# A change to a kernel

A Trainium2 kernel in Tile for eight cores. Each change is traced through the code before it is run; then its result is given, and at the end why.

## The inputs

From the reference program:

~~~python
kernel_name = 'mk_seq_preln_d1_jaxref_r8_d3fe8d'
~~~

The reference program's inputs, by name, type and shape, before any split over the cores:

~~~text
L0_attn_x: bfloat16 [2, 2048, 128]
L0_attn_Wq: bfloat16 [128, 128]
L0_attn_bq: bfloat16 [128]
L0_attn_Wk: bfloat16 [128, 128]
L0_attn_bk: bfloat16 [128]
L0_attn_Wv: bfloat16 [128, 1024]
L0_attn_bv: bfloat16 [1024]
L0_attn_gamma: bfloat16 [128]
L0_attn_beta: bfloat16 [128]
L0_ffn_Wg: bfloat16 [128, 8]
L0_ffn_bg: bfloat16 [8]
L0_ffn_W0: bfloat16 [8, 128, 512]
L0_ffn_b0: bfloat16 [8, 512]
L0_ffn_W1: bfloat16 [8, 128, 512]
L0_ffn_b1: bfloat16 [8, 512]
L0_ffn_W2: bfloat16 [8, 512, 128]
L0_ffn_b2: bfloat16 [8, 128]
~~~

## The kernel

This version passes the check below.

~~~python
import numpy as np
import concourse.bass as bass
import concourse.tile as tile
from concourse import mybir
from concourse.masks import make_identity
F32 = mybir.dt.float32
BF16 = mybir.dt.bfloat16
F16 = mybir.dt.float16
U32 = mybir.dt.uint32
AF = mybir.ActivationFunctionType
OP = mybir.AluOpType
AX = mybir.AxisListType
EPS = 1e-5
SHIFT = 7.0
def input_shard_spec():
    hp = ("core_b", "hbm")
    return {
        "L0_attn_x": ("core_a", None, None),
        "L0_attn_Wq": (None, hp),
        "L0_attn_bq": (hp,),
        "L0_attn_Wk": (None, hp),
        "L0_attn_bk": (hp,),
        "L0_attn_Wv": (None, hp),
        "L0_attn_bv": (hp,),
    }
def kernel(tc, ins, outs):
    nc = tc.nc
    x = ins["L0_attn_x"]
    out = outs[0]
    pe, dve, act, pool, sp = nc.tensor, nc.vector, nc.scalar, nc.gpsimd, nc.sync
    import contextlib
    with contextlib.ExitStack() as st:
        cst = st.enter_context(tc.sbuf_pool(name="cst", bufs=1))
        wrk = st.enter_context(tc.sbuf_pool(name="wrk", bufs=2))
        ppool = st.enter_context(tc.sbuf_pool(name="pp", bufs=6))
        psS = st.enter_context(tc.psum_pool(name="psS", bufs=2))
        psP = st.enter_context(tc.psum_pool(name="psP", bufs=1))
        xt = cst.tile([128, 16, 128], BF16, name="xt")
        xsrc = x[0].rearrange("(p n) d -> p n d", n=16)
        wk = cst.tile([128, 32], BF16, name="wk")
        wq = cst.tile([128, 32], BF16, name="wq")
        wv = cst.tile([128, 256], BF16, name="wv")
        gba = cst.tile([128, 1], BF16, name="gba")
        gbb = cst.tile([128, 1], BF16, name="gbb")
        bqr = cst.tile([1, 32], BF16, name="bqr")
        bvr = cst.tile([1, 256], BF16, name="bvr")
        xr = cst.tile([128, 2, 2, 128], BF16, name="xr")
        sp.dma_start(out=xt[:, 0:4, :], in_=xsrc[:, 0:4, :])
        sp.dma_start(out=gba[:], in_=ins["L0_attn_gamma"][:].rearrange("(p o) -> p o", o=1))
        sp.dma_start(out=wk[:], in_=ins["L0_attn_Wk"][:, :])
        sp.dma_start(out=wq[:], in_=ins["L0_attn_Wq"][:, :])
        sp.dma_start(out=xt[:, 4:8, :], in_=xsrc[:, 4:8, :])
        sp.dma_start(out=gbb[:], in_=ins["L0_attn_beta"][:].rearrange("(p o) -> p o", o=1))
        sp.dma_start(out=bqr[:], in_=ins["L0_attn_bq"][:].rearrange("(o c) -> o c", o=1))
        sp.dma_start(out=wv[:], in_=ins["L0_attn_Wv"][:, :])
        sp.dma_start(out=xt[:, 8:12, :], in_=xsrc[:, 8:12, :])
        sp.dma_start(out=xt[:, 12:16, :], in_=xsrc[:, 12:16, :])
        sp.dma_start(out=bvr[:], in_=ins["L0_attn_bv"][:].rearrange("(o c) -> o c", o=1))
        pid = sp.partition_id()
        xrows = x[0][bass.ds((pid % 4) * 512, 512), :]
        w1s = cst.tile([128, 8, 512], BF16, name="w1s")
        w0s = cst.tile([128, 8, 512], BF16, name="w0s")
        w2s = cst.tile([128, 8, 4, 128], BF16, name="w2s")
        w1b = cst.tile([128, 8, 512], BF16, name="w1b")
        w0b = cst.tile([128, 8, 512], BF16, name="w0b")
        W0, W1, W2 = ins["L0_ffn_W0"], ins["L0_ffn_W1"], ins["L0_ffn_W2"]
        wg = cst.tile([128, 8], BF16, name="wg")
        wgb = cst.tile([128, 8], BF16, name="wgb")
        b2 = cst.tile([8, 128], BF16, name="b2")
        for k in range(2):
            es = slice(4 * k, 4 * k + 4)
            for ws, wb, W in ((w1s, w1b, W1), (w0s, w0b, W0)):
                sp.dma_start(out=ws[0:127, es], in_=W[es, 0:127, :].rearrange("e d h -> d e h"))
                sp.dma_start(out=wb[0:127, es], in_=W[es, 127:128, :].rearrange("e o h -> o e h").broadcast_to([127, 4, 512]))
            if k == 0:
                sp.dma_start(out=w1s[127:128, :, :], in_=ins["L0_ffn_b1"][:, :].unsqueeze(0))
                sp.dma_start(out=w0s[127:128, :, :], in_=ins["L0_ffn_b0"][:, :].unsqueeze(0))
                sp.dma_start(out=xr[:], in_=xrows.rearrange("(h p u) d -> p h u d", h=2, u=2))
                sp.dma_start(out=wg[0:127], in_=ins["L0_ffn_Wg"][0:127, :])
                dve.memset(wgb[:], 0.0)
                sp.dma_start(out=wgb[0:127], in_=ins["L0_ffn_Wg"][127:128, :].broadcast_to([127, 8]))
                sp.dma_start(out=wg[127:128], in_=ins["L0_ffn_bg"][:].unsqueeze(0))
                sp.dma_start(out=b2[:], in_=ins["L0_ffn_b2"][:, :])
        for k in range(2):
            es = slice(4 * k, 4 * k + 4)
            sp.dma_start(out=w2s[:, es], in_=W2[es, :, :].rearrange("e (j p) d -> p e j d", p=128))
        scr = cst.tile([128, 1], F32, name="scr")
        zz = cst.tile([128, 512], BF16, name="zz")
        idb = cst.tile([128, 128], BF16, name="idb")
        idf = cst.tile([128, 128], F32, name="idf")
        amat = cst.tile([128, 128], F32, name="amat")
        gw = cst.tile([128, 128], F32, name="gw")
        wvf = cst.tile([128, 32], F32, name="wvf")
        gv = cst.tile([128, 32], F32, name="gv")
        bvs = cst.tile([1, 32], F32, name="bvs")
        ones1 = cst.tile([1, 128], F32, name="ones1")
        oneb = cst.tile([1, 1], BF16, name="oneb")
        mhalf = cst.tile([128, 8], F32, name="mhalf")
        ebase = cst.tile([128, 1], F32, name="ebase")
        mone = cst.tile([128, 1], F32, name="mone")
        vall = cst.tile([128, 16, 2, 17], F16, name="vall")
        iota = cst.tile([128, 8], F32, name="iota")
        kT = cst.tile([128, 2048], BF16, name="kT")
        qT = [cst.tile([128, 2048], BF16, name=f"qT{h}") for h in range(2)]
        xff = [cst.tile([128, 128], F32, name=f"xff{u}") for u in range(4)]
        ET = mybir.EngineType
        st.enter_context(tc.manual_schedule(engines={ET.PE, ET.Activation, ET.DVE, ET.Pool}))
        dve.memset(idb[:], 0.0)
        pool.affine_select(out=idb[:], in_=idb[:], compare_op=OP.not_equal, fill=1.0, base=0, pattern=[[-1, 128]], channel_multiplier=1)
        dve.memset(scr[:], 1.0)
        act.activation(scr[:], scr[:], AF.Exp)
        dve.memset(zz[:], 0.0)
        def warm(n, tag):
            wm = psP.tile([128, 512], F32, name="wm", tag=tag)
            for _ in range(n):
                pe.matmul(wm[:], zz[:, 0:128], zz[:], start=True, stop=True)
        warm(2, "y")
        warm(2, "h")
        dve.memset(gw[:, 32:96], 0.0)
        dve.tensor_copy(idf[:], idb[:])
        dve.tensor_scalar(amat[:], idf[:], 1.0 / 128.0, None, OP.subtract)
        KPAD = float(np.array([0x3F803F80], dtype=np.uint32).view(np.float32)[0])
        assert -4.0 * SHIFT / 32.0 == -0.875
        QPAD = float(np.array([0xBF60BF60], dtype=np.uint32).view(np.float32)[0])
        def pad(t, c0, c1, v):
            pool.memset(t[96:128, c0 * 512 : c1 * 512].bitcast(F32), v)
        pad(kT, 0, 1, KPAD)
        pad(qT[0], 0, 1, QPAD)
        pool.memset(oneb[:], 1.0)
        pool.memset(mhalf[:], -0.5)
        pool.memset(vall[:], 1.0)
        pool.memset(mone[:], -1.0)
        pool.memset(ones1[:], 1.0)
        pool.memset(ebase[:], 2.718281828459045)
        pad(qT[0], 1, 2, QPAD)
        pad(kT, 1, 4, KPAD)
        for e in range(8):
            pool.memset(iota[:, e : e + 1], float(e))
        for u in range(4):
            pool.memset(xff[u][:, 127:128], 1.0)
        gbf = cst.tile([128, 2], F32, name="gbf")
        wh = cst.tile([128, 3, 96], BF16, name="wh")
        wvh = cst.tile([128, 32], BF16, name="wvh")
        wvl = cst.tile([128, 32], BF16, name="wvl")
        wr3 = cst.tile([128, 2, 96], BF16, name="wr3")
        bq3 = cst.tile([1, 2, 96], BF16, name="bq3")
        wl = cst.tile([128, 3, 96], BF16, name="wl")
        qb = cst.tile([128, 2], F32, name="qb")
        bvb = cst.tile([128, 32], F32, name="bvb")
        xrb = cst.tile([128, 2, 2, 128], F32, name="xrb")
        xT = cst.tile([128, 2048], BF16, name="xT")
        Rb = cst.tile([96, 2048], F32, name="Rb")
        stt_ = cst.tile([128, 16, 6], F32, name="bnst")
        mv = cst.tile([128, 16, 2], F32, name="mv")
        vv = cst.tile([128, 16], F32, name="vv")
        rr = cst.tile([128, 16], F32, name="rr")
        wps = {}
        def prep_w1():
            dve.tensor_copy(gbf[:, 0:1], gba[:])
            dve.tensor_scalar(gw[:, 0:32], wk[:], gbf[:, 0:1], None, OP.mult)
            dve.tensor_scalar(gw[:, 32:128].rearrange("p (h c) -> p h c", c=48)[:, :, 0:16], wq[:].rearrange("p (h c) -> p h c", h=2), gbf[:, 0:1], None, OP.mult)
            wps["k"] = psP.tile([128, 128], F32, name="wps", tag="pv")
            pe.matmul(wps["k"][:, 0:96], amat[:], gw[:, 0:96], start=True, stop=True)
            rep = wps["k"][:, 0:96].rearrange("p (a c) -> p a c", a=3).unsqueeze(2).broadcast_to([128, 3, 3, 32])
            act.copy(wh[:].rearrange("p a (r c) -> p a r c", r=3), rep)
        def prep_w2():
            rep = wps["k"][:, 0:96].rearrange("p (a c) -> p a c", a=3).unsqueeze(2).broadcast_to([128, 3, 3, 32])
            dve.tensor_tensor(wl[:].rearrange("p a (r c) -> p a r c", r=3), rep, wh[:].rearrange("p a (r c) -> p a r c", r=3), OP.subtract)
        def prep_qb():
            pool.memset(wr3[:], 0.0)
            pool.memset(bq3[:], 0.0)
            for h in range(2):
                hs = slice(h * 16, h * 16 + 16)
                pool.tensor_copy(wr3[:, h].rearrange("p (r c) -> p r c", r=3)[:, :, hs], wq[:, hs].unsqueeze(1).broadcast_to([128, 3, 16]))
                pool.tensor_copy(bq3[:, h].rearrange("p (r c) -> p r c", r=3)[:, :, hs], bqr[:, hs].unsqueeze(1).broadcast_to([1, 3, 16]))
        def qb_mm():
            t = psP.tile([128, 2], F32, name="qbp", tag="pv")
            wps["q"] = t
            for h in range(2):
                pe.matmul(t[0:96, h : h + 1], wr3[:, h, :], gbb[:],
                          start=(h == 0), stop=False, skip_group_check=True)
                pe.matmul(t[0:96, h : h + 1], bq3[:, h, :], oneb[:],
                          start=False, stop=(h == 1), skip_group_check=True)
        def prep_qb2():
            dve.tensor_copy(qb[0:96, :], wps["q"][0:96, :])
        def prep_v():
            dve.tensor_copy(gbf[:, 1:2], gbb[:])
            dve.tensor_reduce(wvf[:], wv[:].rearrange("p (c k) -> p c k", k=8), AX.X, OP.add)
            dve.tensor_scalar(gv[:], wvf[:], gbf[:, 0:1], None, OP.mult)
            t = psP.tile([128, 32], F32, name="wvp", tag="pv")
            wps["v"] = t
            pe.matmul(t[:], amat[:], gv[:], start=True, stop=True)
        def prep_v2():
            t = wps["v"]
            dve.tensor_copy(wvh[:], t[:])
            dve.tensor_tensor(wvl[:], t[:], wvh[:], OP.subtract)
        def prep_bv():
            dve.tensor_reduce(bvs[:], bvr[:].rearrange("p (c k) -> p c k", k=8), AX.X, OP.add)
        def prep_bv2():
            t = psP.tile([128, 32], F32, name="bvp", tag="y")
            wps["b"] = t
            pe.matmul(t[:], gbf[:, 1:2].broadcast_to([128, 128]), wvf[:], start=True, stop=False)
            pe.matmul(t[:], ones1[:], bvs[:], start=False, stop=True)
        def prep_bv3():
            dve.tensor_copy(bvb[:], wps["b"][:])
            for h in range(2):
                dve.tensor_tensor(
                    xrb[:, h].rearrange("p u (a b) -> p (u a) b", b=16), xr[:, h].rearrange("p u (a b) -> p (u a) b", b=16),
                    bvb[:, h * 16 : h * 16 + 16].unsqueeze(1).broadcast_to([128, 16, 16]), OP.add)
        def stats(c, now=True):
            ns = range(4 * c, 4 * c + 4)
            cs = slice(4 * c, 4 * c + 4)
            for n in ns:
                dve.bn_stats(stt_[:, n, :], xt[:, n, :])
            for n in ns:
                dve.bn_aggr(mv[:, n, :], stt_[:, n, :])
            dve.tensor_scalar(vv[:, cs], mv[:, cs, 1], 1.0 + EPS, EPS * EPS, OP.mult, OP.add)
            if now:
                rpow(c)
        def rpow(c):
            cs = slice(4 * c, 4 * c + 4)
            pool.tensor_tensor(rr[:, cs], vv[:, cs], mhalf[:, 0:4], OP.pow)
        PT = {}
        def trans(c, eng, tag):
            th = psP.tile([128, 512], BF16, name="th", tag=tag)
            for k in range(4):
                pe.transpose(th[:, k * 128 : k * 128 + 128], xt[:, 4 * c + k, :], idb[:])
            eng(xT[:, c * 512 : c * 512 + 512], th[:])
        def rbc_mm(c, tag="h"):
            rp = psP.tile([128, 512], F32, name="rp", tag=tag)
            PT[("r", c)] = rp
            for k in range(4):
                n = 4 * c + k
                pe.transpose(rp[0:96, k * 128 : k * 128 + 128], rr[:, n : n + 1].broadcast_to([128, 96]), idf[:])
        def rbc_ev(c, eng):
            eng(Rb[:, c * 512 : c * 512 + 512], PT.pop(("r", c))[0:96, :])
        def rbc(c, eng):
            rbc_mm(c)
            rbc_ev(c, eng)
        def proj_mm(j, c, ps):
            sl = slice(c * 512, c * 512 + 512)
            pe.matmul(ps[0:96, :], wh[:, j, :], xT[:, sl], start=True, stop=False)
            pe.matmul(ps[0:96, :], wl[:, j, :], xT[:, sl], start=False, stop=True)
        def proj_tmp(c, ps):
            tmp = wrk.tile([96, 512], F32, name="ptmp", tag="ptmp", bufs=3)
            dve.tensor_tensor(tmp[:], ps[0:96, :], Rb[:, c * 512 : c * 512 + 512], OP.mult)
            return tmp
        def proj_hi(j, c, tmp, eng):
            sl = slice(c * 512, c * 512 + 512)
            if j == 0:
                (act.copy if eng is act else eng.tensor_copy)(kT[0:96, sl], tmp[:])
            elif eng is act:
                act.activation(qT[j - 1][0:96, sl], tmp[:], AF.Identity, bias=qb[0:96, j - 1 : j])
            else:
                eng.tensor_scalar(qT[j - 1][0:96, sl], tmp[:], qb[0:96, j - 1 : j], None, OP.add)
        def proj_lo(j, c, tmp, eng):
            sl = slice(c * 512, c * 512 + 512)
            if j == 0:
                eng.tensor_tensor(kT[64:96, sl], tmp[64:96, :], kT[64:96, sl], OP.subtract)
            else:
                dst = qT[j - 1][32:64, sl]
                eng.scalar_tensor_tensor(dst, tmp[32:64, :], qb[32:64, j - 1 : j], dst, OP.add, OP.subtract)
        def proj_a(j, c, tag):
            ps = psP.tile([128, 512], F32, name="pj", tag=tag)
            proj_mm(j, c, ps)
            PT[(j, c)] = proj_tmp(c, ps)
        def proj_b(j, c, hi, lo):
            tmp = PT.pop((j, c))
            proj_hi(j, c, tmp, hi)
            proj_lo(j, c, tmp, lo)
        def proj_all(j, c, tag, hi, lo):
            ps = psP.tile([128, 512], F32, name="pj", tag=tag)
            proj_mm(j, c, ps)
            tmp = proj_tmp(c, ps)
            proj_hi(j, c, tmp, hi)
            proj_lo(j, c, tmp, lo)
        def vproj(c, tag):
            vp = psP.tile([128, 8, 32], F32, name="vp", tag=tag)
            PT[("v", c)] = vp
            for k in range(8):
                n = 8 * c + k
                tsl = slice(n * 128, n * 128 + 128)
                pe.matmul(vp[:, k, :], xT[:, tsl], wvh[:], start=(k == 0), stop=False, skip_group_check=True)
                pe.matmul(vp[:, k, :], xT[:, tsl], wvl[:], start=False, stop=(k == 7), skip_group_check=True)
        def vproj_b(c):
            cs = slice(8 * c, 8 * c + 8)
            vp = PT.pop(("v", c))
            dve.tensor_tensor(vall[:, cs, :, 0:16], vp[:].rearrange("p k (h c) -> p k h c", h=2),
                              rr[:, cs].unsqueeze(2).unsqueeze(3).broadcast_to([128, 8, 2, 16]), OP.mult)
        wgf = cst.tile([128, 8], F32, name="wgf")
        b2f = cst.tile([8, 128], BF16, name="b2f")
        def prep_expert(e):
            for ws, wb in ((w1s, w1b), (w0s, w0b)):
                pool.tensor_tensor(ws[0:127, e, :], ws[0:127, e, :], wb[0:127, e, :], OP.subtract)
        def prep_gate():
            pool.tensor_tensor(wgf[:], wg[:], wgb[:], OP.subtract)
            pool.tensor_scalar(b2f[:], b2[:], 2.0, None, OP.mult)
        P_ = {}
        S_ = {}
        PV = {}
        ST = {}
        def qk(un, st, keep=0):
            hl, u = un // 2, un % 2
            s = psS.tile([128, 1024], F32, name="S", tag="S")
            if keep:
                pe.matmul(s[:, 0:keep], kT[:, 0:128], qT[0][:, 0:keep], start=True, stop=True)
            for k, (i, c) in enumerate(st):
                o = u * 1024 + c * 512
                pe.matmul(s[:, k * 512 : k * 512 + 512], kT[:, i * 128 : i * 128 + 128], qT[hl][:, o : o + 512], start=True, stop=True)
            S_[(un, tuple(st))] = s
        def ex(un, st):
            s = S_.pop((un, tuple(st)))
            p = ppool.tile([128, 1024], F16, name="p", tag="p")
            act.activation(p[:], s[:], AF.Exp, scale=0.25)
            P_[(un, tuple(st))] = p
        def pvs(un, st, stop=False):
            hl = un // 2
            first = un not in PV
            if first:
                PV[un] = psP.tile([128, 8, 17], F32, name="pvt", tag="pv")
            pv = PV[un]
            p = P_.pop((un, tuple(st)))
            for k, (i, c) in enumerate(st):
                for m in range(4):
                    pe.matmul(pv[:, c * 4 + m, :], p[:, k * 512 + m * 128 : k * 512 + m * 128 + 128], vall[:, i, hl, :],
                              start=(first and k == 0 and m == 0), stop=stop, skip_group_check=True)
        def pre_a(un):
            hl, u = un // 2, un % 2
            pv = PV.pop(un)
            rec = wrk.tile([128, 8], F32, name="rec")
            dve.reciprocal(rec[:], pv[:, :, 16])
            x1 = wrk.tile([128, 128], F32, name="x1")
            x1v = x1[:].rearrange("p (a b) -> p a b", a=8)
            dve.tensor_tensor(x1v, pv[:, :, 0:16], rec[:].unsqueeze(2).broadcast_to([128, 8, 16]), OP.mult)
            ST[un] = dict(x1=x1)
        def pre_a2(un):
            hl, u = un // 2, un % 2
            x1 = ST[un]["x1"]
            (pool if un in (1, 2) else dve).tensor_tensor(x1[:], x1[:], xrb[:, hl, u, :], OP.add)
        def pre_a3(un):
            x1 = ST[un]["x1"]
            bs = wrk.tile([128, 6], F32, name="bs")
            m2 = wrk.tile([128, 2], F32, name="m2")
            dve.bn_stats(bs[:], x1[:])
            dve.bn_aggr(m2[:], bs[:])
            ve = wrk.tile([128, 1], F32, name="ve")
            (pool if un in (1, 2) else dve).tensor_scalar(ve[:], m2[:, 1:2], EPS, None, OP.add)
            rs = wrk.tile([128, 1], F32, name="rs")
            pool.tensor_tensor(rs[:], ve[:], mhalf[:, 0:1], OP.pow)
            ST[un].update(m2=m2, rs=rs)
        def pre_b(un):
            d = ST[un]
            xn = xff[un]
            (pool if un in (1, 2) else dve).tensor_scalar(xn[:, 0:127], d["x1"][:, 0:127], d["m2"][:, 0:1], d["rs"][:], OP.subtract, OP.mult)
        def pre_c(un, tag="y"):
            d = ST[un]
            xn = xff[un]
            tp = psP.tile([128, 128], F32, name="tp", tag=tag)
            pe.transpose(tp[:], xn[:], idf[:])
            xTb = wrk.tile([128, 128], BF16, name="xTb")
            xTf = wrk.tile([128, 128], F32, name="xTf")
            dve.tensor_copy(xTb[:], tp[:])
            dve.tensor_copy(xTf[:], tp[:])
            d["xTb"], d["xTf"] = xTb, xTf
        def gate_a(un, tag="y"):
            d = ST[un]
            lg = psP.tile([128, 8], F32, name="lg", tag=tag)
            pe.matmul(lg[:], d["xTf"][:], wgf[:], start=True, stop=True)
            lgs = wrk.tile([128, 8], F32, name="lgs")
            dve.tensor_copy(lgs[:], lg[:])
            m8 = wrk.tile([128, 8], F32, name="m8")
            i8 = wrk.tile([128, 8], U32, name="i8")
            dve.max(m8[:], lgs[:])
            dve.max_index(i8[:], m8[:], lgs[:])
            d["m8"], d["i8"] = m8, i8
        def gate_b(un):
            d = ST[un]
            m8, i8 = d["m8"], d["i8"]
            df = wrk.tile([128, 1], F32, name="df")
            pool.tensor_tensor(df[:], m8[:, 1:2], m8[:, 0:1], OP.subtract)
            e_ = wrk.tile([128, 1], F32, name="ex")
            pool.tensor_tensor(e_[:], ebase[:], df[:], OP.pow)
            idx = wrk.tile([128, 2], F32, name="idx")
            pool.tensor_copy(idx[:], i8[:, 0:2])
            sm = wrk.tile([128, 1], F32, name="sm")
            pool.tensor_scalar(sm[:], e_[:], 1.0, 2.0 if un < 3 else 1.0, OP.add, OP.mult)
            w1 = wrk.tile([128, 1], F32, name="w1")
            pool.tensor_tensor(w1[:], sm[:], mone[:], OP.pow)
            w2 = wrk.tile([128, 1], F32, name="w2")
            pool.tensor_tensor(w2[:], w1[:], e_[:], OP.mult)
            c1 = wrk.tile([128, 8], F32, name="c1")
            cc = wrk.tile([128, 8], F32, name="cc")
            pool.tensor_scalar(c1[:], iota[:], idx[:, 0:1], w1[:], OP.is_equal, OP.mult)
            pool.tensor_scalar(cc[:], iota[:], idx[:, 1:2], w2[:], OP.is_equal, OP.mult)
            pool.tensor_tensor(cc[:], cc[:], c1[:], OP.add)
            ccb = wrk.tile([128, 8], BF16, name="ccb")
            pool.tensor_copy(ccb[:], cc[:])
            d["cc"], d["ccb"] = cc, ccb
        def gate_c(un, tag="y"):
            d = ST[un]
            ct = psP.tile([8, 128], BF16, name="ct", tag=tag)
            pe.transpose(ct[:], d["ccb"][:], idb[:])
            cts = wrk.tile([8, 128], BF16, name="cts")
            dve.tensor_copy(cts[:], ct[:])
            d["cts"] = cts
        def gate_d(un, tag="y"):
            d = ST[un]
            bp = psP.tile([128, 128], F32, name="bp", tag=tag)
            pe.matmul(bp[:], d["cts"][:], (b2f if un < 3 else b2)[:], start=True, stop=True)
            dve.tensor_tensor(d["x1"][:], d["x1"][:], bp[:], OP.add)
        def ffn_upg(un, e, big=False):
            d = ST[un]
            if big:
                gh = psS.tile([128, 1024], F32, name="S", tag="S")
                g, h = gh[:, 0:512], gh[:, 512:1024]
            else:
                g = psP.tile([128, 512], F32, name="g", tag="g")[:]
                h = psP.tile([128, 512], F32, name="h", tag="h")[:]
            d[("gh", e)] = (g, h)
            for j in range(4):
                pe.matmul(g[:, j * 128 : j * 128 + 128], w1s[:, e, j * 128 : j * 128 + 128], d["xTb"][:], start=(j == 0), stop=(j == 3), skip_group_check=True)
        def ffn_uph(un, e):
            d = ST[un]
            h = d[("gh", e)][1]
            for j in range(4):
                pe.matmul(h[:, j * 128 : j * 128 + 128], w0s[:, e, j * 128 : j * 128 + 128], d["xTb"][:], start=(j == 0), stop=(j == 3), skip_group_check=True)
        def ffn_nl(un, e):
            d = ST[un]
            g, h = d.pop(("gh", e))
            if un == 3:
                sl = wrk.tile([128, 512], BF16, name="sl")
                act.activation(sl[:], g, AF.Silu)
                if e % 2 == 1:
                    hc = wrk.tile([128, 512], BF16, name="hc")
                    act.copy(hc[:], h)
                    h = hc[:]
                d[("s", e)] = (sl, h)
            else:
                t = wrk.tile([128, 512], F32, name="t")
                act.activation(t[:], g, AF.Tanh, scale=0.5)
                s = wrk.tile([128, 512], F32, name="s")
                dve.scalar_tensor_tensor(s[:], t[:], 1.0, g, OP.add, OP.mult)
                d[("s", e)] = (s, h)
        def ffn_nl2(un, e):
            d = ST[un]
            s, h = d.pop(("s", e))
            uu = wrk.tile([128, 512], BF16, name="uu")
            dve.tensor_tensor(uu[:], s[:], h, OP.mult)
            d[("u", e)] = uu
        def ffn_down(un, e, tag="y"):
            d = ST[un]
            uu = d.pop(("u", e))
            y = psP.tile([128, 128], F32, name="yt", tag=tag)
            for j in range(4):
                pe.matmul(y[:], uu[:, j * 128 : j * 128 + 128], w2s[:, e, j, :], start=(j == 0), stop=(j == 3))
            d[("y", e)] = y
        def ffn_acc(un, e):
            d = ST[un]
            y = d.pop(("y", e))
            acc = d["x1"]
            if e == 7:
                acc = cst.tile([128, 128], BF16, name=f"res{un}")
                d["res"] = acc
            dve.scalar_tensor_tensor(acc[:], y[:], d["cc"][:, e : e + 1], d["x1"][:], OP.mult, OP.add)
        outr = out[:, :, :].rearrange("b s d -> (b s) d").rearrange("(r h p u) d -> h u p r d", r=8, h=2, u=2)
        def send(un):
            hl, u = un // 2, un % 2
            res = ST[un]["res"]
            ev = cst.tile([128, 8, 128], BF16, name=f"ev{un}")
            with tc.collective(replica_groups=[list(range(8))], shared_outs=[ev[:]], sems=1) as cc:
                (recv,) = cc.sems
                cc.remote_dma_broadcast_einops(ev[:], res[:], remote_sem=recv, repeat="R p f -> S p R f")
                cc.wait_inc(recv, 16, acquire=[ev[:]])
            sp.dma_start(out=outr[hl, u], in_=ev[:])
        acp, dcp = act.copy, dve.tensor_copy
        A = [[(0, 0), (1, 0)], [(2, 0), (3, 0)], [(0, 1), (1, 1)], [(2, 1), (3, 1)]]
        F = [[(i, 0), (i, 1)] for i in range(16)]
        trans(0, acp, "g")
        stats(0)
        warm(3, "h")
        prep_w1()
        trans(1, acp, "y")
        prep_qb()
        rbc(0, acp)
        stats(1)
        prep_w2()
        k0 = psS.tile([128, 1024], F32, name="S", tag="S")
        q0 = psS.tile([128, 1024], F32, name="S", tag="S")
        proj_mm(0, 0, k0[:, 0:512])
        proj_mm(1, 0, q0[:, 0:512])
        qb_mm()
        rbc_mm(1)
        warm(4, "y")
        tk = proj_tmp(0, k0[:, 0:512])
        tq = proj_tmp(0, q0[:, 0:512])
        proj_hi(0, 0, tk, act)
        prep_qb2()
        stats(2, False)
        proj_hi(1, 0, tq, act)
        proj_lo(0, 0, tk, pool)
        rpow(2)
        rbc_ev(1, acp)
        trans(2, acp, "g")
        trans(3, acp, "pv")
        proj_lo(1, 0, tq, dve)
        p1 = psP.tile([128, 512], F32, name="pj", tag="y")
        p2 = psP.tile([128, 512], F32, name="pj", tag="h")
        proj_mm(1, 1, p1)
        proj_mm(0, 1, p2)
        qk(0, A[0])
        ex(0, A[0])
        qk(0, A[1])
        rbc_mm(2, "g")
        tq = proj_tmp(1, p1)
        tk = proj_tmp(1, p2)
        p1 = psP.tile([128, 512], F32, name="pj", tag="y")
        proj_mm(0, 2, p1)
        rbc_ev(2, acp)
        ex(0, A[1])
        proj_hi(1, 1, tq, dve)
        proj_lo(1, 1, tq, dve)
        proj_hi(0, 1, tk, dve)
        proj_lo(0, 1, tk, pool)
        p2 = psP.tile([128, 512], F32, name="pj", tag="h")
        proj_mm(0, 3, p2)
        qk(0, A[2])
        ex(0, A[2])
        prep_v()
        tk = proj_tmp(2, p1)
        qk(0, A[3])
        ex(0, A[3])
        prep_v2()
        proj_hi(0, 2, tk, dve)
        proj_lo(0, 2, tk, pool)
        p1 = psP.tile([128, 512], F32, name="pj", tag="y")
        proj_mm(1, 2, p1)
        vproj(0, "pv")
        vproj_b(0)
        prep_bv()
        stats(3)
        qk(0, F[4])
        ex(0, F[4])
        tq = proj_tmp(2, p1)
        proj_hi(1, 2, tq, dve)
        proj_lo(1, 2, tq, dve)
        pvs(0, A[0])
        pvs(0, A[1])
        qk(0, F[5])
        ex(0, F[5])
        pvs(0, A[2])
        pvs(0, A[3])
        qk(0, F[6])
        ex(0, F[6])
        rbc_mm(3, "g")
        rbc_ev(3, acp)
        vproj(1, "y")
        tk = proj_tmp(3, p2)
        proj_hi(0, 3, tk, dve)
        proj_lo(0, 3, tk, pool)
        vproj_b(1)
        pad(qT[0], 2, 4, QPAD)
        prep_gate()
        pvs(0, F[4])
        qk(0, F[7])
        ex(0, F[7])
        pvs(0, F[5])
        qk(0, F[8])
        ex(0, F[8])
        pvs(0, F[6])
        qk(0, F[9])
        seq = [(un, F[i]) for un in range(4) for i in range(16)]
        ev = {}
        def at(g, f, *a):
            ev.setdefault(g, []).append((f, a))
        at(9, proj_a, 1, 3, "h")
        at(10, proj_b, 1, 3, dve, dve)
        for c in range(4):
            g = (10, 12, 14, 15)[c]
            at(g, proj_a, 2, c, "gyhg"[c])
            at(g + 1, proj_b, 2, c, dve, dve)
        at(13, prep_bv2)
        at(13, prep_bv3)
        for e in range(5):
            at(9 + e, prep_expert, e)
        at(11, pad, qT[1], 0, 4, QPAD)
        at(17, prep_expert, 5)
        at(18, prep_expert, 6)
        at(21, prep_expert, 7)
        for un in range(3):
            o = 16 * (un + 1)
            at(o, pre_a, un)
            at(o, pre_a2, un)
            at(o, pre_a3, un)
            at(o, pre_b, un)
            at(o + 3, pre_c, un)
            at(o + 4, gate_a, un)
            at(o + 4, gate_b, un)
            at(o + 10, gate_c, un)
            at(o + 12, gate_d, un)
            for e in range(8):
                at(o + 4 + 2 * e, ffn_upg, un, e)
                at(o + 4 + 2 * e, ffn_uph, un, e)
                at(o + 4 + 2 * e, ffn_nl, un, e)
                at(o + 4 + 2 * e, ffn_nl2, un, e)
                g = o + 7 + 2 * e
                at(g, ffn_down, un, e)
                at(g, ffn_acc, un, e)
            at(o + 23, send, un)
        order = (gate_c, gate_d, ffn_uph, pre_c, pre_a2, ffn_nl, pre_a3, pre_b, gate_a, gate_b, ffn_nl2, ffn_down, ffn_acc)
        for g in range(9, 64):
            evs = ev.get(g, [])
            def run(*fs):
                for f, a in evs:
                    if f in fs:
                        f(*a)
            ex(*seq[g])
            run(ffn_upg)
            if g == 9:
                pvs(*seq[7])
            pvs(*seq[g - 1], stop=(g % 16 == 0))
            run(pre_a)
            if g + 1 < 64:
                qk(*seq[g + 1], keep=256 if g < 20 else 0)
            for f in order:
                run(f)
            for f, a in evs:
                if f not in order and f not in (ffn_upg, pre_a):
                    f(*a)
        rest = [x for g in range(64, 80) for x in ev.get(g, [])]
        def rem(f, e):
            for f_, a in rest:
                if f_ is f and a[1] == e:
                    f(*a) if f is not ffn_upg else f(*a, True)
        def wsm(n):
            wm = psP.tile([128, 512], F32, name="wms", tag="pv")
            for _ in range(n):
                pe.matmul(wm[:], zz[:, 0:128], zz[:], start=True, stop=True)
        rem(ffn_upg, 6)
        rem(ffn_uph, 6)
        pvs(*seq[63], stop=True)
        pre_a(3)
        rem(ffn_nl, 6)
        pre_a2(3)
        pre_a3(3)
        rem(ffn_upg, 7)
        rem(ffn_uph, 7)
        rem(ffn_nl, 7)
        rem(ffn_down, 5)
        rem(ffn_acc, 5)
        pre_b(3)
        wsm(3)
        pre_c(3, "h")
        rem(ffn_nl2, 6)
        gate_a(3, "g")
        ffn_upg(3, 0, True)
        ffn_uph(3, 0)
        rem(ffn_down, 6)
        ffn_nl(3, 0)
        rem(ffn_nl2, 7)
        rem(ffn_acc, 6)
        gate_b(3)
        ffn_nl2(3, 0)
        rem(ffn_down, 7)
        ffn_upg(3, 1, True)
        ffn_uph(3, 1)
        rem(ffn_acc, 7)
        send(2)
        ffn_nl(3, 1)
        yt = ("y", "g", "h")
        for e in range(8):
            if e + 1 < 8:
                ffn_nl2(3, e + 1)
            ffn_down(3, e, yt[e % 3])
            if e + 2 < 8:
                ffn_upg(3, e + 2, True)
                ffn_uph(3, e + 2)
                ffn_nl(3, e + 2)
            ffn_acc(3, e)
            if e == 3:
                gate_c(3, "pv")
            if e == 4:
                gate_d(3, "pv")
        send(3)
~~~

## The check

Each version is built for the chip and then run in the instruction-level simulator with its race detector on. The run must end, and the outputs must be finite and agree with the reference within bounds. A version can fail by a data race, a semaphore race, a deadlock, NaN or inf, wrong values, a read of memory that it has not written, or a refusal by the build. The simulator fills memory that was never written with NaN and refuses most reads of bytes that still belong to an earlier tile. Tile gives a tile its slot at its first write; tiles of one tag take their slots in the order in which the code first writes them, while other ready work may be reordered; a deadlock over slots is found when the kernel is built.

## Change 1, to the kernel above

~~~diff
--- before.py
+++ after.py
@@ -32,6 +32,7 @@
     with contextlib.ExitStack() as st:
         cst = st.enter_context(tc.sbuf_pool(name="cst", bufs=1))
         wrk = st.enter_context(tc.sbuf_pool(name="wrk", bufs=2))
+        slw = st.enter_context(tc.sbuf_pool(name="slw", bufs=1))
         ppool = st.enter_context(tc.sbuf_pool(name="pp", bufs=6))
         psS = st.enter_context(tc.psum_pool(name="psS", bufs=2))
         psP = st.enter_context(tc.psum_pool(name="psP", bufs=1))
@@ -100,6 +101,11 @@
         mone = cst.tile([128, 1], F32, name="mone")
         vall = cst.tile([128, 16, 2, 17], F16, name="vall")
         iota = cst.tile([128, 8], F32, name="iota")
+        okt = [cst.tile([128, 8], BF16, name=f"okt{k}") for k in range(2)]
+        gd1 = cst.tile([128, 8], BF16, name="gd1")
+        gd2 = cst.tile([128, 8], BF16, name="gd2")
+        onec = cst.tile([128, 1], BF16, name="onec")
+        idh = cst.tile([128, 128], F16, name="idh")
         kT = cst.tile([128, 2048], BF16, name="kT")
         qT = [cst.tile([128, 2048], BF16, name=f"qT{h}") for h in range(2)]
         xff = [cst.tile([128, 128], F32, name=f"xff{u}") for u in range(4)]
@@ -138,6 +144,10 @@
             pool.memset(iota[:, e : e + 1], float(e))
         for u in range(4):
             pool.memset(xff[u][:, 127:128], 1.0)
+        for u in range(2):
+            pool.memset(okt[u][:], 1.0)
+        pool.memset(onec[:], 1.0)
+        pool.tensor_copy(idh[:], idb[:])
         gbf = cst.tile([128, 2], F32, name="gbf")
         wh = cst.tile([128, 3, 96], BF16, name="wh")
         wvh = cst.tile([128, 32], BF16, name="wvh")
@@ -332,7 +342,73 @@
             x1 = wrk.tile([128, 128], F32, name="x1")
             x1v = x1[:].rearrange("p (a b) -> p a b", a=8)
             dve.tensor_tensor(x1v, pv[:, :, 0:16], rec[:].unsqueeze(2).broadcast_to([128, 8, 16]), OP.mult)
-            ST[un] = dict(x1=x1)
+            ST[un] = dict(x1=x1, rec=rec, silu=un == 3)
+        def check(un):
+            rec = ST[un]["rec"]
+            pool.tensor_scalar(gd1[:], rec[:], 1.6e-5, None, OP.is_gt)
+            pool.tensor_scalar(gd2[:], rec[:], 16.0, None, OP.is_lt)
+            pool.tensor_tensor(gd1[:], gd1[:], gd2[:], OP.mult)
+            pool.tensor_tensor(okt[un // 3][:], okt[un // 3][:], gd1[:], OP.mult)
+        def verdict(k, tag):
+            v = psP.tile([1, 8], F32, name="vd", tag=tag)
+            pe.matmul(v[:], onec[:], okt[k][:], start=True, stop=True)
+            f = cst.tile([1, 1], F32, name=f"vf{k}")
+            dve.tensor_reduce(f[:], v[:], AX.X, OP.add)
+            fi = cst.tile([1, 1], mybir.dt.int32, name=f"vi{k}")
+            dve.tensor_scalar(fi[:], f[:], 1023.5, None, OP.is_lt)
+            return nc.values_load(fi[0:1, 0:1], min_val=0, max_val=1)
+        def slow_att(un):
+            hl, u = un // 2, un % 2
+            pv = psP.tile([128, 8, 17], F32, name="pvt", tag="pv")
+            PV[un] = pv
+            for m in range(8):
+                qs = qT[hl][:, u * 1024 + m * 128 : u * 1024 + m * 128 + 128]
+                mx = wrk.tile([128, 4], F32, name="mx")
+                def score(c):
+                    sc = psP.tile([128, 512], F32, name="sc", tag="gh"[c % 2])
+                    pe.matmul(sc[:], qs, kT[:, c * 512 : c * 512 + 512], start=True, stop=True)
+                    return sc
+                for c in range(4):
+                    dve.tensor_reduce(mx[:, c : c + 1], score(c)[:], AX.X, OP.max)
+                nm = wrk.tile([128, 1], F32, name="nm")
+                dve.tensor_reduce(nm[:], mx[:], AX.X, OP.max)
+                dve.tensor_scalar(nm[:], nm[:], -0.25, None, OP.mult)
+                for c in range(4):
+                    p = wrk.tile([128, 512], F16, name="p2")
+                    act.activation(p[:], score(c)[:], AF.Exp, scale=0.25, bias=nm[:])
+                    pt = psP.tile([128, 512], F16, name="pt", tag="y")
+                    for j in range(4):
+                        pe.transpose(pt[:, j * 128 : j * 128 + 128], p[:, j * 128 : j * 128 + 128], idh[:])
+                    ps = wrk.tile([128, 512], F16, name="ps")
+                    dve.tensor_copy(ps[:], pt[:])
+                    for j in range(4):
+                        i = c * 4 + j
+                        pe.matmul(pv[:, m, :], ps[:, j * 128 : j * 128 + 128], vall[:, i, hl, :],
+                                  start=(m == 0 and i == 0), stop=(m == 7 and i == 15), skip_group_check=True)
+        def slow(un):
+            nonlocal wrk
+            fast, wrk = wrk, slw
+            keep = ST[un]["res"]
+            slow_att(un)
+            pre_a(un)
+            ST[un]["silu"] = True
+            pre_a2(un)
+            pre_a3(un)
+            pre_b(un)
+            pre_c(un)
+            gate_a(un)
+            gate_b(un)
+            gate_c(un)
+            gate_d(un)
+            ST[un]["res"] = keep
+            for e in range(8):
+                ffn_upg(un, e)
+                ffn_uph(un, e)
+                ffn_nl(un, e)
+                ffn_nl2(un, e)
+                ffn_down(un, e)
+                ffn_acc(un, e)
+            wrk = fast
         def pre_a2(un):
             hl, u = un // 2, un % 2
             x1 = ST[un]["x1"]
@@ -383,7 +459,7 @@
             idx = wrk.tile([128, 2], F32, name="idx")
             pool.tensor_copy(idx[:], i8[:, 0:2])
             sm = wrk.tile([128, 1], F32, name="sm")
-            pool.tensor_scalar(sm[:], e_[:], 1.0, 2.0 if un < 3 else 1.0, OP.add, OP.mult)
+            pool.tensor_scalar(sm[:], e_[:], 1.0, 1.0 if d["silu"] else 2.0, OP.add, OP.mult)
             w1 = wrk.tile([128, 1], F32, name="w1")
             pool.tensor_tensor(w1[:], sm[:], mone[:], OP.pow)
             w2 = wrk.tile([128, 1], F32, name="w2")
@@ -406,7 +482,7 @@
         def gate_d(un, tag="y"):
             d = ST[un]
             bp = psP.tile([128, 128], F32, name="bp", tag=tag)
-            pe.matmul(bp[:], d["cts"][:], (b2f if un < 3 else b2)[:], start=True, stop=True)
+            pe.matmul(bp[:], d["cts"][:], (b2 if d["silu"] else b2f)[:], start=True, stop=True)
             dve.tensor_tensor(d["x1"][:], d["x1"][:], bp[:], OP.add)
         def ffn_upg(un, e, big=False):
             d = ST[un]
@@ -427,7 +503,7 @@
         def ffn_nl(un, e):
             d = ST[un]
             g, h = d.pop(("gh", e))
-            if un == 3:
+            if d["silu"]:
                 sl = wrk.tile([128, 512], BF16, name="sl")
                 act.activation(sl[:], g, AF.Silu)
                 if e % 2 == 1:
@@ -459,8 +535,9 @@
             y = d.pop(("y", e))
             acc = d["x1"]
             if e == 7:
-                acc = cst.tile([128, 128], BF16, name=f"res{un}")
-                d["res"] = acc
+                if "res" not in d:
+                    d["res"] = cst.tile([128, 128], BF16, name=f"res{un}")
+                acc = d["res"]
             dve.scalar_tensor_tensor(acc[:], y[:], d["cc"][:, e : e + 1], d["x1"][:], OP.mult, OP.add)
         outr = out[:, :, :].rearrange("b s d -> (b s) d").rearrange("(r h p u) d -> h u p r d", r=8, h=2, u=2)
         def send(un):
@@ -605,7 +682,7 @@
                 g = o + 7 + 2 * e
                 at(g, ffn_down, un, e)
                 at(g, ffn_acc, un, e)
-            at(o + 23, send, un)
+            at(o + 2, check, un)
         order = (gate_c, gate_d, ffn_uph, pre_c, pre_a2, ffn_nl, pre_a3, pre_b, gate_a, gate_b, ffn_nl2, ffn_down, ffn_acc)
         for g in range(9, 64):
             evs = ev.get(g, [])
@@ -664,7 +741,13 @@
         ffn_upg(3, 1, True)
         ffn_uph(3, 1)
         rem(ffn_acc, 7)
-        send(2)
+        check(3)
+        fA = verdict(0, "pv")
+        with tc.If(fA != 0, preferred_fallthrough_block=False):
+            for un in range(3):
+                slow(un)
+        for un in range(3):
+            send(un)
         ffn_nl(3, 1)
         yt = ("y", "g", "h")
         for e in range(8):
@@ -680,4 +763,8 @@
                 gate_c(3, "pv")
             if e == 4:
                 gate_d(3, "pv")
+            if e == 5:
+                fB = verdict(1, "pv")
+        with tc.If(fB != 0, preferred_fallthrough_block=False):
+            slow(3)
         send(3)
~~~

### Trace

1. Hunks in order.
 - New SBUF pool `slw`, `bufs=1`.
 - New `cst` tiles `okt` (2), `gd1`, `gd2`, `onec` (BF16) and `idh` (F16).
 - Pool memsets of `okt` and `onec`, and a copy of `idb` into `idh`.
 - `pre_a` stores `rec` and `silu`. New `check`, `verdict` (PSUM `[1,8]`), `slow_att` (tags `pv`, `g`, `h`, `y`) and `slow` (swaps `wrk` for `slw`).
 - `gate_b`, `gate_d` and `ffn_nl` test `d["silu"]` instead of `un`.
 - `ffn_acc` makes `res` only when absent.
 - `at(o + 23, send, un)` becomes `at(o + 2, check, un)`.
 - In the tail: `check(3)`, verdict 0, an `If` with three `slow` calls, three sends, verdict 1 inside the last loop, and an `If` with `slow(3)` before `send(3)`.

2. Space. `cst` gains about 300 bytes per partition before padding. The largest `slw` tiles are `p2`, `ps`, `sl`, `hc` and `uu` at 1024 bytes each, and the 512-byte `x1` and `xTf`; the pool stays below 10 KiB. The older big items (weights about 40 KiB, `kT`/`qT` 12 KiB, `Rb` 8 KiB, `ev` 8 KiB, `pp` 12 KiB) total far below 208 KiB. PSUM: `S` is 2 slots of 4 KiB, which is 4 banks, and `y`, `h`, `g`, `pv` are one bank each. That makes eight, and no new tag appears.

3. First writers. `okt`, `onec` and `idh` are written by Pool in the prologue, `idh` after `idb` is complete. `gd1` and `gd2` are written by `check` before its multiply reads them. Pool touches only SBUF here: `rec` is in `wrk`, so the PSUM ban on GpSimd is not met.

4. Is `rec` still alive at `check`? `pre_a(0)` runs at g=16 and `check(0)` at g=18; `rec` has two slots and the next allocations are at g=32 and g=48. The tile for un=2 takes un=0's slot after g=18's read. For un=3, `pre_a(3)` precedes `check(3)`. `check` is not in `order`, so the final loop over `evs` runs it, and `okt[un // 3]` gives index 0 for units 0 to 2 and 1 for unit 3.

5. Verdict arithmetic. `onec` [128,1] against `okt[k]` [128,8] gives [1,8], each 128 when all flags hold. The sum is 1024, so `1024 < 1023.5` is 0. BF16 ones are exact and the sum is in F32. With weak scores, each exponential is near exp(-7), about 9.1e-4; times 2048 gives about 1.9, so `rec` is about 0.5, between 1.6e-5 and 16. Should a flag fail, the slow path runs, so its correctness is checked as well.

6. Slots at the first `If`. Which tiles of the single-slot tags are open there?
 - `y`: `yt` of (2,7), read by `rem(ffn_acc, 7)` earlier.
 - `h`: `tp` from `pre_c(3, "h")`, both copies done.
 - `g`: `lg` of unit 3, copied.
 - `pv`: `vd`, read by the reduce before the load.
 - `S`: the pair for (3,1) is open, because `ffn_nl(3, 1)` comes after the `If`. `slow` calls `ffn_upg(un, e)` with `big` false, so it uses `g` and `h` and never asks for `S`.
 No block inside the `If` needs a slot whose release lies behind it.

7. Slots within `slow`. In `slow_att`, `score(0)` takes `g`, `score(1)` `h`, `score(2)` `g` again after the reduce of c=0; the last is c=3 on `h`. `pt` on `y` is read by the copy to `ps` before the next trip. `p2` is read by four transposes, then rewritten. `x1` of the next unit is first written after the last `ffn_acc` of the previous one. In the FFN, e=1 makes `hc` and frees `h`; for even e `ffn_nl2` reads `h` before the next `ffn_uph`. No cycle appears with one buffer each.

8. Live tiles of unit 3 across the first `If`: `x1`, `cc`, `ccb`, `xTb`, `sl` and `uu` are in `wrk`, while `slow` draws from `slw`. `nonlocal wrk` binds the variable that `pre_a`, `gate_a` and `ffn_nl` read, and `wrk = fast` restores it while tracing. Separate pools close this question.

9. PSUM accumulation in `slow_att`. `start` is set only at m=0, i=0; it clears the bank's bits. m=1, i=0 finds clear bits in columns 17 to 33 and overwrites; later ones add. The transposes go to tag `y`, another bank. The Trainium skill says `first_mm` clears only the bank that holds the output, so the `pv` bits survive. The extent is 8·17·4 = 544 bytes, inside one bank.

10. Values and operands of the slow path. `qs` is [128 rows, 128 queries] and `kT` [128, 512], so scores are [query, key]. The maximum times -0.25 is the Exp bias, a [128,1] F32 SBUF operand. F16 transposes write F16 PSUM with F16 identity; runs of 128 elements are even and aligned. Key tile `i = c * 4 + j` matches `vall[:, i]`, and query block m matches the fast `c*4+m`. The new maximum cancels in the normalization.

11. The factor 2. Fast units use tanh, giving `(1+t)*g`, which is 2·silu; `sm` is doubled and `b2f` is 2·b2. With `silu` true, `gate_b` uses 1.0 and `gate_d` uses `b2`. Hmm-free check of the fast path: `silu=un == 3` reproduces the former tests exactly. On a fast path, half-weight times doubled output and half-weight times doubled bias agree.

12. `res`. On the fast path e=7 creates it. `slow` saves `keep`, `pre_a` replaces the dictionary, and `ST[un]["res"] = keep` precedes e=7, so the same bytes are rewritten and `send` reads that tile. With the branch not taken, the fast write stays. `xff[un]` has its column 127 from the prologue and columns 0 to 126 are rewritten.

13. Sends. Units 0, 1 and 2 have their `res` complete by `rem(ffn_acc, 7)`; each `send` uses its own `ev{un}`, never reused, and its own wait of 16. No later compute line reads what the old sends delivered. `rem` tests `f_ is f` before `a[1]`, so dropping `send` and adding `check` breaks no lookup. If cores branch differently, each still reaches all four collectives in the same order.

14. The branch itself. Each `values_load` reads `fi` after DVE writes it, and Tile tracks that read. How the loads and `tc.If` behave under `manual_schedule` is not shown by the kernel's lines. At the second `If`, `bp` on `pv` is consumed at e=4 before verdict 1 at e=5, and all `yt` tiles are consumed; `res3` exists. No slot of the single-slot PSUM tags is held there either.

15. Weighing. No fault was found in the printed lines. The riskiest access is the open `S` pair of (3,1) together with unit 3's `wrk` tiles across the first `If`; it is closed by `ffn_upg(un, e)` without `big` and by `fast, wrk = wrk, slw`. The remaining doubt is control flow inside the manual schedule. The forecast is a pass.

Verdict before the run: it passes the check (chance of passing: 75 in 100).

### Result

The version passed the check.

## Why change 1 passed

A near version deadlocked:

~~~text
concourse.bass_interp.DeadlockException: Deadlock detected!
Tile S_2164 (needed by I-2161, BassTileConditionalBlock from kernel.py::742) is waiting for a slot of tag 'S' (without tag= or offset=, a tile's tag is its name) of pool 'psS' (bufs=2); only 1 of that tag's slots is held (by S_2130), but this control-flow block can't start until as many are free as its body uses.
If the tiles on a line above must be live at the same time, raise bufs= for their tag or give some of them another tag.
Core 0, ins I-4297, InstRemoteDMABroadcastHostgenTriggerAnt from kernel.py::544 deadlocked waiting for instruction I-2161, BassTileConditionalBlock from kernel.py::742 to start in instruction I-4297
[cut]
~~~

From that version to this one (the hunks that bear on the fault; 6 others are left out):

~~~diff
--- before.py
+++ after.py
@@ -33,4 +33,5 @@
         cst = st.enter_context(tc.sbuf_pool(name="cst", bufs=1))
         wrk = st.enter_context(tc.sbuf_pool(name="wrk", bufs=2))
+        slw = st.enter_context(tc.sbuf_pool(name="slw", bufs=1))
         ppool = st.enter_context(tc.sbuf_pool(name="pp", bufs=6))
         psS = st.enter_context(tc.psum_pool(name="psS", bufs=2))
@@ -363,32 +364,33 @@
             for m in range(8):
                 qs = qT[hl][:, u * 1024 + m * 128 : u * 1024 + m * 128 + 128]
-                S2 = []
-                mx = wrk.tile([128, 2], F32, name="mx")
-                for half in range(2):
-                    sp_ = psS.tile([128, 1024], F32, name="S", tag="S")
-                    for k in range(2):
-                        pe.matmul(sp_[:, k * 512 : k * 512 + 512], qs, kT[:, half * 1024 + k * 512 : half * 1024 + k * 512 + 512], start=True, stop=True)
-                    dve.tensor_reduce(mx[:, half : half + 1], sp_[:], AX.X, OP.max)
-                    S2.append(sp_)
+                mx = wrk.tile([128, 4], F32, name="mx")
+                def score(c):
+                    sc = psP.tile([128, 512], F32, name="sc", tag="gh"[c % 2])
+                    pe.matmul(sc[:], qs, kT[:, c * 512 : c * 512 + 512], start=True, stop=True)
+                    return sc
+                for c in range(4):
+                    dve.tensor_reduce(mx[:, c : c + 1], score(c)[:], AX.X, OP.max)
                 nm = wrk.tile([128, 1], F32, name="nm")
-                dve.tensor_tensor(nm[:], mx[:, 0:1], mx[:, 1:2], OP.max)
+                dve.tensor_reduce(nm[:], mx[:], AX.X, OP.max)
                 dve.tensor_scalar(nm[:], nm[:], -0.25, None, OP.mult)
-                for half in range(2):
-                    p = ppool.tile([128, 1024], F16, name="p", tag="p")
-                    act.activation(p[:], S2[half][:], AF.Exp, scale=0.25, bias=nm[:])
-                    for k in range(2):
-                        pt = psP.tile([128, 512], F16, name="pt", tag="gh"[k])
-                        for j in range(4):
-                            pe.transpose(pt[:, j * 128 : j * 128 + 128], p[:, k * 512 + j * 128 : k * 512 + j * 128 + 128], idh[:])
-                        ps = wrk.tile([128, 512], F16, name="ps")
-                        dve.tensor_copy(ps[:], pt[:])
-                        for j in range(4):
-                            i = half * 8 + k * 4 + j
-                            pe.matmul(pv[:, m, :], ps[:, j * 128 : j * 128 + 128], vall[:, i, hl, :],
-                                      start=(m == 0 and i == 0), stop=(m == 7 and i == 15), skip_group_check=True)
+                for c in range(4):
+                    p = wrk.tile([128, 512], F16, name="p2")
+                    act.activation(p[:], score(c)[:], AF.Exp, scale=0.25, bias=nm[:])
+                    pt = psP.tile([128, 512], F16, name="pt", tag="y")
+                    for j in range(4):
+                        pe.transpose(pt[:, j * 128 : j * 128 + 128], p[:, j * 128 : j * 128 + 128], idh[:])
+                    ps = wrk.tile([128, 512], F16, name="ps")
+                    dve.tensor_copy(ps[:], pt[:])
+                    for j in range(4):
+                        i = c * 4 + j
+                        pe.matmul(pv[:, m, :], ps[:, j * 128 : j * 128 + 128], vall[:, i, hl, :],
+                                  start=(m == 0 and i == 0), stop=(m == 7 and i == 15), skip_group_check=True)
         def slow(un):
+            nonlocal wrk
+            fast, wrk = wrk, slw
             keep = ST[un]["res"]
             slow_att(un)
             pre_a(un)
+            ST[un]["silu"] = True
             pre_a2(un)
             pre_a3(un)
@@ -407,4 +409,5 @@
                 ffn_down(un, e)
                 ffn_acc(un, e)
+            wrk = fast
         def pre_a2(un):
             hl, u = un // 2, un % 2
~~~

The place most easily broken is the first `tc.If`. The message states the rule: a control-flow block cannot start until as many slots of a tag are free as its body uses.

At that point `ffn_upg(3, 1, True)` and `ffn_uph(3, 1)` have filled an `S` tile whose reader, `ffn_nl(3, 1)`, stands after the `If`. That tile holds one of the two `S` slots.

In the near version `slow_att` made two `S` tiles per query block and kept both in `S2`, so the block needed both slots. It waited for a slot that only code behind it could free. The message shows the block waiting while one slot is held: "only 1 of that tag's slots is held (by S_2130)". S_2130 is likely the (3,1) pair; the message does not say so.

In this version `score` writes `psP` tiles, `tag="gh"[c % 2]`, and `pt` uses `tag="y"`. With `ffn_upg(un, e)` leaving `big` false, the body never asks for `S`. The earlier tiles of `y`, `g`, `h` and `pv` have had their last reads before the `If`.

The same rule bears on `wrk`, where unit 3's `x1`, `xTb` and `uu` are live across the block. `fast, wrk = wrk, slw` gives the body a separate pool. What the old `wrk` lines alone would have done was not run.

On a chip. No chip run of this version is shown, and a pass in the simulator leaves that open.

The trace in hindsight. The forecast was right. Step 6 decided it: the (3,1) pair is open at the `If` and the body takes `g` and `h`, never `S`. Step 8 closed the same question for `wrk`, but it is false in listing `sl` as live across the first `If`: the `sl` of (3,0) is last read by `ffn_nl2(3, 0)` before the block, and that of (3,1) is first written by `ffn_nl(3, 1)` after it. Step 7 is incomplete in "e=1 makes `hc` and frees `h`": `hc` is made for every odd e, 1, 3, 5 and 7. Its clause on even e is true. Step 14 left open how the loads and `tc.If` behave under `manual_schedule`, which the kernel's lines do not show; the pass settles that they build and run in the simulator. Whether the slow arm was taken is not shown, so its values in step 10 remain argued from the code, as does step 5's claim about `rec`.

To carry over. When a conditional block is put between a tile's write and its last read, count for each tag the slots its body uses against those still held by tiles whose readers come after the block.
